# A change to a kernel

A Trainium2 kernel in raw Bass. Each change is traced through the code before it is run; then its result is given, and at the end why.

## The inputs

From the reference program:

~~~python
kernel_name = 'mk_flamingo_gated_d4_seqx_r8_5ba76f'
~~~

The reference program's inputs, by name, type and shape:

~~~text
x: float32 [32, 128, 128]
ctx_1024: float32 [32, 128, 128]
mask_BxS2_ff1: float32 [32, 128]
mask_Bx1xS2_bf1: bool [32, 1, 128]
mask_1x1xSxS2_ff0: float32 [1, 1, 128, 128]
mask_BxS2_ik0: int32 [32, 128]
g_xattn: float32 [4]
g_ffn: float32 [4]
L0_xattn_Wq: float32 [128, 128]
L0_xattn_bq: float32 [128]
L0_xattn_Wk: float32 [128, 128]
L0_xattn_bk: float32 [128]
L0_xattn_Wv: float32 [128, 128]
L0_xattn_bv: float32 [128]
L0_xattn_Wo: float32 [128, 128]
L0_xattn_bo: float32 [128]
L0_ffn_Wg: float32 [8, 128]
L0_ffn_bg: float32 [8]
L0_ffn_bias: float32 [8]
L0_ffn_W1: float32 [8, 512, 128]
L0_ffn_b1: float32 [8, 512]
L0_ffn_W2: float32 [8, 128, 512]
L0_ffn_b2: float32 [8, 128]
L0_ffn_Ws1: float32 [512, 128]
L0_ffn_bs1: float32 [512]
L0_ffn_Ws2: float32 [128, 512]
L0_ffn_bs2: float32 [128]
L1_xattn_wq: float32 [128, 128]
L1_xattn_wk: float32 [128, 128]
L1_xattn_wv: float32 [128, 128]
L1_xattn_ln_gamma: float32 [128]
L1_xattn_ln_beta: float32 [128]
L1_xattn_dense_w: float32 [128, 128]
L1_xattn_dense_b: float32 [128]
L1_ffn_Wr: float32 [128, 8]
L1_ffn_br: float32 [8]
L1_ffn_W1: float32 [8, 128, 256]
L1_ffn_b1: float32 [8, 256]
L1_ffn_W2: float32 [8, 256, 128]
L1_ffn_b2: float32 [8, 128]
L2_xattn_Wq: float32 [128, 128]
L2_xattn_bq: float32 [128]
L2_xattn_Wk: float32 [128, 128]
L2_xattn_bk: float32 [128]
L2_xattn_Wv: float32 [128, 128]
L2_xattn_bv: float32 [128]
L2_xattn_Wo: float32 [128, 128]
L2_xattn_bo: float32 [128]
L2_ffn_router_w: float32 [8, 128]
L2_ffn_w1: float32 [8, 128, 512]
L2_ffn_b1: float32 [8, 512]
L2_ffn_w2: float32 [8, 512, 128]
L2_ffn_b2: float32 [8, 128]
L3_xattn_Wq: float32 [128, 128]
L3_xattn_bq: float32 [128]
L3_xattn_Wk: float32 [128, 128]
L3_xattn_bk: float32 [128]
L3_xattn_Wv: float32 [128, 128]
L3_xattn_bv: float32 [128]
L3_xattn_Wo: float32 [128, 128]
L3_xattn_bo: float32 [128]
L3_ffn_w1: float32 [128, 512]
L3_ffn_b1: float32 [512]
L3_ffn_w2: float32 [512, 128]
L3_ffn_b2: float32 [128]
~~~

## The kernel

This version passes the check below. Parts that the changes do not touch are left out, as marked.

~~~python
import numpy as np
import concourse.bass as bass
from concourse import mybir
from contextlib import ExitStack
F32 = mybir.dt.float32
I32 = mybir.dt.int32
U8 = mybir.dt.uint8
ALU = mybir.AluOpType
ACT = mybir.ActivationFunctionType
AX = mybir.AxisListType.X
P = 128
D = 128
NB = 32
HEADS = 16
HD = D // HEADS
GROUPS = 4
PER = HEADS // GROUPS
# ... lines 18 to 21 left out
EPS = 1e-5
EPS_LN1 = 1e-6
EPS_K = 1e-6
NEG = 1e9
class Batch:
    def __init__(self, i, c):
        self.i, self.c = i, c
        self.n = i * 2 + c if not isinstance(i, int) else 2 * i + c
        self.slot = c % 2
        self.turn = i + c // 2
    def shift(self, k):
        return Batch(self.i, self.c + k)
def wait(eng, sem, value):
    if isinstance(value, int) and value <= 0:
# ... lines 36 to 50 stand in the diff
    return t[:, bass.ds(n * w, w)]
def moments(nc, dve, chain, base, stats, mean, var, total, gap):
    s = stats.rearrange("p (n c) -> p n c", c=6)
    nc.vector.tensor_tensor(mean, s[:, :, 1], s[:, :, 4], ALU.add)
    nc.vector.tensor_tensor(gap, s[:, :, 1], s[:, :, 4], ALU.subtract)
    nc.vector.tensor_tensor(total, s[:, :, 2], s[:, :, 5], ALU.add).then_inc(chain, 1)
    dve.wait_ge(chain, base + 1)
    nc.vector.tensor_scalar(mean, mean, 0.5, None, ALU.mult)
    nc.vector.scalar_tensor_tensor(out=gap, in0=gap, scalar=0.25, in1=gap, op0=ALU.mult, op1=ALU.mult).then_inc(chain, 1)
    dve.wait_ge(chain, base + 2)
    nc.vector.scalar_tensor_tensor(out=var, in0=total, scalar=1.0 / D, in1=gap, op0=ALU.mult, op1=ALU.add).then_inc(chain, 1)
    dve.wait_ge(chain, base + 3)
def rebuild_norm_scale(nc, sem, core, eps):
    chain, ready, root = sem("chain"), sem("var_ready"), sem("root_ready")
    done = sem("rstd_ready")
    with nc.Block() as block:
        @block.vector
        def _(dve):
            moments(nc, dve, chain, 0, core.stats[:], core.mean[:], core.var[:], core.half_sum[:], core.half_gap[:])
            nc.vector.tensor_scalar(core.rstd[:], core.var[:], eps, None, ALU.add).then_inc(ready, 1)
            dve.wait_ge(root, 1)
            nc.vector.reciprocal(core.rstd[:], core.root[:]).then_inc(done, 1)
            dve.wait_ge(done, 1)
        @block.scalar
        def _(act):
            act.wait_ge(ready, 1)
            nc.scalar.activation(core.root[:], core.rstd[:], ACT.Sqrt).then_inc(root, 1)
def softmax_attention(nc, sem, core, w, masked, src):
    ctx_in = [sem("ctx_in0"), sem("ctx_in1")]
    xn_ready = sem("xn_ready")
    xnT_ready, xnT_out = sem("xnT_ready"), sem("xnT_out")
    proj = sem("proj")
    q_out, k_out, v_out = sem("q_out"), sem("k_out"), sem("v_out")
    k_plain, bias_ready = sem("k_plain"), sem("bias_ready")
    scores, biased, top, shifted, expd = sem("scores"), sem("biased"), sem("top"), sem("shifted"), sem("expd")
    turned, probs_out, mixed = sem("turned"), sem("probs_out"), sem("mixed")
    recip, normed = sem("recip"), sem("normed")
    oT_ready, oT_out, y_ready = sem("oT_ready"), sem("oT_out"), sem("y_ready")
# ... lines 89 to 94 stand in the diff
            def load(b):
                wait(sp, proj, b.n - 1)
                sp.dma_start(core.ctxT[b.slot][:], core.ctxT_dram[bass.ds(b.n, 1) if not isinstance(b.n, int) else slice(b.n, b.n + 1)]
                             .rearrange("o d t -> d (o t)")).then_inc(ctx_in[b.slot], 16)
            load(Batch(0, 0))
            load(Batch(0, 1))
            with sp.Fori(0, (NB - 2) // 2) as i:
                for u in (0, 1):
# ... lines 103 to 253 stand in the diff
    proj, chain, var_ready, root_ready = sem("proj"), sem("chain"), sem("var_ready"), sem("root_ready")
    kv_in, kv_ready, qT_ready, qT_out, kv_out = sem("kv_in"), sem("kv_ready"), sem("qT_ready"), sem("qT_out"), sem("kv_out")
    att_ready, att_out, attT_ready, attT_out, y_ready = sem("att_ready"), sem("att_out"), sem("attT_ready"), sem("attT_out"), sem("y_ready")
    S, T, A, O = core.bankS, core.bankT, core.bankA, core.bankO
    B4 = BLOCK
    where = [S[0][:, 0:512], S[0][:, 512:1024], S[1][:, 0:512]]
    L = core.lin
    STEPS = 25
    with nc.Block() as block:
        @block.sync
        def _(sp):
            with sp.Fori(0, NB // B4) as r:
                wait(sp, proj, r)
                sp.dma_start(L.ctxT[:].rearrange("d (b t) -> d b t", b=B4),
                             core.ctxT_dram[bass.ds(r * B4, B4)].rearrange("b d t -> d b t")).then_inc(ctx_in, 16)
        @block.vector
        def _(dve):
            with dve.Fori(0, NB // B4) as r:
# ... lines 272 to 280 left out
                ins.then_inc(xn_ready, 1)
                dve.wait_ge(proj, r + 1)
# ... lines 283 to 289 left out
                nc.vector.tensor_scalar(L.var[:, 0:12], L.var[:, 0:12], EPS_LN1, None, ALU.add).then_inc(var_ready, 1)
# ... lines 291 to 310 left out
                for j in range(B4):
                    src = (A if j < 2 else O)[:, (j % 2) * 256:(j % 2) * 256 + 129]
# ... lines 313 to 339 left out
                dve.wait_ge(y_ready, r + 1)
# ... lines 341 to 348 left out
                nc.vector.tensor_scalar(L.var[:, 0:B4], L.var[:, 0:B4], EPS_LN1, None, ALU.add).then_inc(var_ready, 1)
# ... lines 350 to 357 left out
                xt = core.x[:, bass.ds(r * (B4 * D), B4 * D)]
# ... lines 359 to 365 left out
        def _(act):
            with act.Fori(0, NB // B4) as r:
                act.wait_ge(xnT_ready, r + 1)
                nc.scalar.activation(L.xnT[:], A[:, 0:512], ACT.Copy).then_inc(xnT_out, 1)
                act.wait_ge(var_ready, r * 2 + 1)
                nc.scalar.activation(L.root[:, 0:12], L.var[:, 0:12], ACT.Sqrt).then_inc(root_ready, 1)
                act.wait_ge(qT_ready, r + 1)
                nc.scalar.activation(L.qT[:], S[1][:, 512:1024], ACT.Copy).then_inc(qT_out, 1)
                act.wait_ge(attT_ready, r + 1)
                nc.scalar.activation(L.attT[:], A[:, 0:512], ACT.Copy).then_inc(attT_out, 1)
                act.wait_ge(var_ready, r * 2 + 2)
                nc.scalar.activation(L.root[:, 0:B4], L.var[:, 0:B4], ACT.Sqrt).then_inc(root_ready, 1)
        @block.tensor
        def _(pe):
            with pe.Fori(0, NB // B4) as r:
                pe.wait_ge(xn_ready, r + 1)
                for j in range(B4):
                    last = nc.tensor.transpose(A[:, j * P:(j + 1) * P], L.xn[:, j * D:(j + 1) * D], core.ident[:])
                last.then_inc(xnT_ready, 1)
                pe.wait_ge(ctx_in, r * 16 + 16)
                pe.wait_ge(xnT_out, r + 1)
# ... lines 387 to 389 left out
                last.then_inc(proj, 1)
# ... lines 391 to 411 left out
                last.then_inc(y_ready, 1)
def norm_and_route(nc, sem, core, w):
    xn_ready, xnT_ready, xnT_out, logit_ready, logit_out = (sem("xn_ready"), sem("xnT_ready"), sem("xnT_out"), sem("logit_ready"), sem("logit_out"))
    T, A = core.bankT, [core.bankA, core.bankO]
    routed = w.router is not None
    per = 2 if routed else 1
    with nc.Block() as block:
        @block.vector
        def _(dve):
            with dve.Fori(0, NB // 2) as i:
                for u in (0, 1):
                    n = Batch(i, u)
                    wait(dve, xnT_ready, n.n - 1) if u else wait(dve, xnT_ready, n.i * 2)
                    nc.vector.tensor_scalar(core.xn[u][:], tile_of(core.x, n.n), tile_of(core.mean, n.n, 1),
                                            tile_of(core.rstd, n.n, 1), ALU.subtract, ALU.mult).then_inc(xn_ready, 1)
                if routed:
                    for u in (0, 1):
                        n = Batch(i, u)
                        dve.wait_ge(logit_ready, n.n + 1)
                        nc.vector.tensor_tensor(tile_of(core.logits, n.n, E), A[u][:, 0:E], w.router_bias[:], ALU.add).then_inc(logit_out, 1)
        @block.scalar
        def _(act):
            with act.Fori(0, NB // 2) as i:
                for u in (0, 1):
                    n = Batch(i, u)
                    act.wait_ge(xnT_ready, n.n + 1)
                    if routed:
                        act.wait_ge(logit_ready, i * 2)
                        nc.scalar.activation(core.xnTs[u][:], T[u][:, 0:P], ACT.Copy).then_inc(xnT_out, 1)
                    nc.scalar.activation(tile_of(core.xnT, n.n), T[u][:, 0:P], ACT.Copy).then_inc(xnT_out, 1)
        @block.tensor
        def _(pe):
            with pe.Fori(0, NB // 2) as i:
                for u in (0, 1):
                    n = Batch(i, u)
                    pe.wait_ge(xn_ready, n.n + 1)
                    pe.wait_ge(xnT_out, i * (2 * per))
                    nc.tensor.transpose(T[u][:, 0:P], core.xn[u][:], core.ident[:]).then_inc(xnT_ready, 1)
                if routed:
                    for u in (0, 1):
                        n = Batch(i, u)
                        pe.wait_ge(xnT_out, n.n * 2 + 1)
                        pe.wait_ge(logit_out, i * 2)
                        nc.tensor.matmul(A[u][:, 0:E], core.xnTs[u][:], w.router[:], start=True, stop=True).then_inc(logit_ready, 1)
def route(nc, sem, core, kind, gate):
# ... lines 457 to 462 left out
    with nc.Block() as block:
        @block.vector
        def _(dve):
# ... lines 466 to 485 left out
            else:
                link(nc.vector.tensor_reduce(out=R.top[:], in_=v3(core.logits), op=ALU.max, axis=AX))
                nc.vector.tensor_tensor(v3(R.left), v3(core.logits), row(R.top), ALU.subtract).then_inc(act_in, 1)
# ... lines 489 to 511 left out
        def _(act):
            if kind == "top2":
                nc.scalar.activation(R.prob[:], core.logits[:], ACT.Sigmoid).then_inc(act_out, 1)
            else:
                act.wait_ge(act_in, 1)
                nc.scalar.activation(R.prob[:], R.left[:], ACT.Exp).then_inc(act_out, 1)
        @block.tensor
        def _(pe):
            if kind == "capacity":
                pe.wait_ge(rank_in, 1)
                nc.tensor.matmul(core.bankT[0][:, 0:N], core.upper[:], R.one[:], start=True, stop=True)
                nc.tensor.matmul(core.bankT[1][:, 0:N], core.ones[:], R.one[:], start=True, stop=True).then_inc(rank_ready, 1)
def feed_forward(nc, sem, core, w):
    hidden, hidden_out, y_ready, y_read, added, stats_new = (
        sem("hidden"), sem("hidden_out"), sem("y_ready"), sem("y_read"), sem("added"), sem("stats_new"))
    C, X = w.chunks, w.experts
# ... lines 528 to 533 left out
    with nc.Block() as block:
        @block.tensor
        def _(pe):
            with pe.Fori(0, NBLK // 2) as i:
                for j in range(2 * X + 1):
                    e, half = j % X, j // X
                    for c in range(C):
                        if j < 2 * X:
# ... lines 542 to 546 left out
                            nc.tensor.matmul(H[k % 2][:, 0:W], w.w1[:, (e * C + c) * P:(e * C + c + 1) * P],
                                             core.xnT[:, bass.ds(i * (2 * W) + half * W, W)], start=True, stop=True).then_inc(hidden, 1)
                        if j >= 1:
                            t = j - 1
                            f = t % X
                            if c == 0:
                                pe.wait_ge(hidden_out, i * (2 * X * C) + (t + 1) * C)
                                if t >= 2:
                                    pe.wait_ge(y_read, i * (2 * X) + t - 1)
                                else:
                                    pe.wait_ge(y_read, i * (2 * X))
# ... lines 558 to 561 left out
                            if c == C - 1:
                                last.then_inc(y_ready, 1)
        @block.scalar
        def _(act):
            with act.Fori(0, NBLK // 2) as i:
                for j in steps():
                    e = j % X
                    if j >= 2:
                        act.wait_ge(y_ready, i * (2 * X) + j - 1)
                    else:
                        act.wait_ge(y_ready, i * (2 * X))
                    for c in range(C):
                        k = j * C + c
                        act.wait_ge(hidden, i * (2 * X * C) + k + 1)
                        nc.scalar.activation(core.hidden[j % 2][:, c * W:(c + 1) * W], H[k % 2][:, 0:W], w.act,
                                             bias=w.b1[:, e * C + c:e * C + c + 1]).then_inc(hidden_out, 1)
        @block.vector
        def _(dve):
            with dve.Fori(0, NBLK // 2) as i:
                for j in steps():
                    e, half = j % X, j // X
                    dve.wait_ge(y_ready, i * (2 * X) + j + 1)
# ... lines 584 to 590 left out
                    for q in range(BLOCK):
                        xt = tile_of(core.x, tiles[q])
                        last = nc.vector.scalar_tensor_tensor(out=xt, in0=Y[j % 2][:, q * D:(q + 1) * D], scalar=weight(q), in1=xt,
                                                              op0=ALU.mult, op1=ALU.add)
                    last.then_inc(y_read, 1)
                    dve.wait_ge(y_read, i * (2 * X) + j + 1)
                    for q in range(BLOCK):
                        xt = tile_of(core.x, tiles[q])
# ... lines 599 to 601 left out
                    if e == X - 1:
# ... lines 603 to 606 left out
                        last.then_inc(stats_new, 1)
            dve.wait_ge(stats_new, NBLK)
class Named:
    pass
def program(nc, a, out):
    ctx = ExitStack()
    with ctx:
        phase = [""]
        def sb(name, cols, dt=F32):
            return ctx.enter_context(nc.sbuf_tensor(name, [P, cols], dt))
        taken = []
        def sem(name):
            taken.append(nc.alloc_semaphore(name=f"{phase[0]}_{name}"))
            return taken[-1]
        def give_back():
            with nc.Block() as block:
                @block.sync
                def _(sp):
                    for s in taken:
                        sp.sem_clear(s)
# ... lines 627 to 629 left out
        core = Named()
        core.ctxT_dram = a["ctxT"]
        core.bankA = ctx.enter_context(nc.psum_tensor("bankA", [P, 512], F32))
        core.bankS = [ctx.enter_context(nc.psum_tensor(f"bankS{h}", [P, 1024], F32)) for h in range(2)]
        core.bankT = [ctx.enter_context(nc.psum_tensor(f"bankT{h}", [P, 512], F32)) for h in range(2)]
        core.bankO = ctx.enter_context(nc.psum_tensor("bankO", [P, 512], F32))
        core.x = sb("x", NB * D)
        core.xnT = sb("xnT", NB * P)
        core.key_on = sb("key_on", NB * P)
        core.key_neg = sb("key_neg", NB * P)
        core.stats, core.rstd, core.root = sb("stats", NB * 6), sb("rstd", NB), sb("root", NB)
        core.mean, core.var, core.half_sum, core.half_gap, core.pause = sb("mean", NB), sb("var", NB), sb("half_sum", NB), sb("half_gap", NB), sb("pause", 1)
        core.gate = sb("gate", 8)
        core.ident, core.ones, core.upper = sb("ident", P), sb("ones", P), sb("upper", P)
        core.head_of4, core.own_block, core.own_head = sb("head_of4", PER * P), sb("own_block", D), sb("own_head", HEADS)
        core.perm, core.even16 = sb("perm", P), sb("even16", 2)
# ... lines 646 to 654 stand in the diff
        core.probs = [big[:, s * HEADS * P:(s + 1) * HEADS * P] for s in range(2)]
        core.probsT = [big[:, 2 * HEADS * P + s * PER * P:2 * HEADS * P + (s + 1) * PER * P] for s in range(2)]
        core.hidden = core.probs
        L = core.lin = Named()
        L.xn, L.xnT, L.qkv, L.vx, L.kvm, L.qT = cut(big, (512, 512, 1536, 4 * 129, 4 * 144, 512))
        lin = sb("lin", 3 * 512 + 72 + 36 + 12 + 12 + 12 + 64 + 64)
        L.ctxT, L.attT, L.y, L.stat6, L.mean, L.total, L.gap, L.var, L.root, L.rs, L.z, L.zr = cut(
            lin, (512, 512, 512, 72, 12, 12, 12, 12, 12, 12, 64, 64))
        L.twice, L.turned, L.part, L.att = core.key_on[:, 0:1024], core.key_on[:, 1024:2048], core.key_on[:, 2048:2560], core.key_on[:, 2560:3072]
        core.logits, core.weight = sb("logits", NB * E), sb("weight", NB * E)
        R = core.route = Named()
        R.prob, R.one, R.two, R.mark, R.left = (sb("route_" + name, NB * E) for name in ("prob", "one", "two", "mark", "left"))
        R.top, R.best = sb("route_top", NB), sb("route_best", NB)
# ... lines 668 to 672 left out
        first, chain, own1 = sem("first"), sem("chain"), sem("own1")
# ... lines 674 to 686 left out
        w.gate = 1
        w.wq, w.wk, w.wv, w.wd = (weight_tile(f"w{k}1", D, a[f"w{k}1"]) for k in "qkvd")
        w.gamma, w.beta, w.bd = (weight_tile(n, D, a[n].partition_broadcast(P)) for n in ("gamma", "beta", "bd1"))
        w.em = weight_tile("em", NB, a["em"])
        src = weight_tile("src", P, a["src"])
# ... lines 692 to 700 left out
        loads.append((ffn[0].router_bias[:], a["bg0"].partition_broadcast(P)))
        loads.append((extra[:], a["bias0"].partition_broadcast(P)))
        loads.append((ffn[1].router_bias[:], a["br1"].partition_broadcast(P)))
        loads.append((core.gate[:, 0:4], a["g_xattn"].partition_broadcast(P)))
        loads.append((core.gate[:, 4:8], a["g_ffn"].partition_broadcast(P)))
        loads.append((core.x[:].rearrange("p (n d) -> p n d", d=D), a["x"].rearrange("n p d -> p n d")))
        with nc.Block() as block:
            @block.sync
            def _(sp):
                for dst, s in loads:
                    sp.dma_start(dst, s).then_inc(loaded, 16)
                sp.wait_ge(loaded, 16 * len(loads))
            @block.gpsimd
# ... lines 714 to 720 stand in the diff
                pool.memset(core.head_of4[:], 1.0)
                pool.memset(core.own_block[:], 1.0)
                pool.memset(core.own_head[:], 1.0)
                pool.iota(core.countdown[:], pattern=[[0, NB], [-1, E]], base=E, channel_multiplier=0,
                          allow_small_or_imprecise_dtypes=True).then_inc(const0, 1)
                pool.wait_ge(const0, 1)
                pool.affine_select(out=core.ident[:], in_=core.ident[:], compare_op=ALU.not_equal, fill=1.0, base=0,
                                   pattern=[[-1, P]], channel_multiplier=1).then_inc(const1, 1)
                pv = core.perm[:].rearrange("p (h a) -> p h a", h=HEADS)
                pool.affine_select(out=pv, in_=pv, compare_op=ALU.not_equal, fill=1.0, base=0,
                                   pattern=[[-1, HEADS], [-HEADS, P // HEADS]], channel_multiplier=1).then_inc(const1, 1)
                pool.affine_select(out=core.upper[:], in_=core.ones[:], compare_op=ALU.is_ge, fill=0.0, base=0,
                                   pattern=[[1, P]], channel_multiplier=-1).then_inc(const1, 1)
# ... lines 734 to 741 left out
            def _(dve):
                dve.wait_ge(const2, 2)
                hs = core.own_head[:].rearrange("p (g s) -> p s g", s=PER)
                nc.vector.tensor_reduce(out=core.top[:, 0:PER], in_=hs, op=ALU.max, axis=AX).then_inc(chain, 1)
                nc.vector.tensor_reduce(out=core.even16[:], in_=core.own_head[:].rearrange("p (q r s) -> p r q s", r=2, s=2), op=ALU.max,
                                        axis=mybir.AxisListType.XY).then_inc(chain, 1)
                dve.wait_ge(chain, 1)
                nc.vector.tensor_tensor(core.head_of4[:].rearrange("p (s k) -> p s k", k=P), core.head_of4[:].rearrange("p (s k) -> p s k", k=P),
                                        core.top[:, 0:PER].rearrange("p (s o) -> p s o", o=1).to_broadcast([P, PER, P]), ALU.mult).then_inc(chain, 1)
                dve.wait_ge(loaded, 16 * len(loads))
                nc.vector.tensor_tensor(ffn[0].router_bias[:], ffn[0].router_bias[:], extra[:], ALU.add).then_inc(chain, 1)
                nc.vector.memset(ffn[2].router_bias[:], 0.0).then_inc(chain, 1)
                for l in (0, 2, 3):
                    nc.vector.tensor_scalar(W[l].bq[:], W[l].bq[:], float(HD) ** -0.5, None, ALU.mult).then_inc(chain, 1)
                with dve.Fori(0, NB) as n:
                    nc.vector.bn_stats(tile_of(core.stats, n, 6), tile_of(core.x, n)).then_inc(first, 1)
                dve.wait_ge(first, NB)
                dve.wait_ge(chain, 8)
            @block.scalar
            def _(act):
                act.wait_ge(loaded, 16 * len(loads))
                nc.scalar.activation(core.gate[:], core.gate[:], ACT.Tanh).then_inc(gate_done, 1)
        def load_weights(l):
# ... lines 765 to 770 left out
            with nc.Block() as block:
                @block.sync
                def _(sp):
                    for dst, s in parts:
                        sp.dma_start(dst, s).then_inc(landed, 16)
                    sp.wait_ge(landed, 16 * len(parts))
        def load_mask(l):
# ... lines 778 to 780 left out
            with nc.Block() as block:
                @block.sync
                def _(sp):
                    sp.dma_start(raw, a[f"mask{l}"].partition_broadcast(P)).then_inc(landed, 16)
                @block.vector
                def _(dve):
                    dve.wait_ge(landed, 16)
                    nc.vector.tensor_scalar(core.key_on[:], raw, 0.0, None, ALU.not_equal).then_inc(on, 1)
                    dve.wait_ge(on, 1)
                    nc.vector.tensor_scalar(core.key_neg[:], core.key_on[:], -1.0, NEG, ALU.add, ALU.mult).then_inc(neg, 1)
                    dve.wait_ge(neg, 1)
        for l in range(4):
# ... lines 793 to 800 left out
            else:
# ... lines 802 to 804 left out
                softmax_attention(nc, sem, core, W[l], l >= 2, src if l == 3 else None)
# ... lines 806 to 817 left out
        with nc.Block() as block:
            @block.sync
            def _(sp):
                sp.dma_start(out.rearrange("n p d -> p n d"), core.x[:].rearrange("p (n d) -> p n d", d=D)).then_inc(stored, 16)
                sp.wait_ge(stored, 16)
# ... lines 823 to 825 left out
def linear_attention_setup(nc, sem, core):
    done = sem("ones_column")
    with nc.Block() as block:
        @block.vector
        def _(dve):
            nc.vector.memset(core.lin.vx[:], 1.0).then_inc(done, 1)
            dve.wait_ge(done, 1)
def laid_out(inputs):
# ... lines 834 to 849 left out
    def first(m):
# ... lines 851 to 854 left out
    def bias(m):
# ... lines 856 to 883 left out
~~~

## The check

Each version is built for the chip and then run in the instruction-level simulator with its race detector on. The run must end, and the outputs must be finite and agree with the reference within bounds. A version can fail by a data race, a semaphore race, a deadlock, NaN or inf, wrong values, a read of memory that it has not written, or a refusal by the build. The simulator fills memory that was never written with NaN and refuses most reads of bytes that still belong to an earlier tile.

## Change 1, to the kernel above

~~~diff
--- before.py
+++ after.py
@@ -36,15 +36,15 @@
         return
     eng.wait_ge(sem, value)
 def pipelined(eng, step):
-    step(Batch(0, -1), False, False, True)
-    step(Batch(0, 0), False, True, True)
-    step(Batch(0, 1), True, True, True)
-    step(Batch(0, 2), True, True, True)
-    with eng.Fori(0, (NB - 4) // 2) as i:
+    for c in range(-2, 4):
+        step(Batch(0, c))
+    with eng.Fori(0, (NB - 6) // 2) as i:
         for u in (0, 1):
-            step(Batch(i, 3 + u), True, True, True)
-    step(Batch(0, NB - 1), True, True, False)
-    step(Batch(0, NB), True, False, False)
+            step(Batch(i, 4 + u))
+    for c in range(NB - 2, NB + 2):
+        step(Batch(0, c))
+def exists(b):
+    return not isinstance(b.n, int) or 0 <= b.n < NB
 def tile_of(t, n, w=D):
     if isinstance(n, int):
         return t[:, n * w:(n + 1) * w]
@@ -89,6 +89,7 @@
     y_read, x_new, stats_new = sem("y_read"), sem("x_new"), sem("stats_new")
     A, S, T, O = core.bankA, core.bankS, core.bankT, core.bankO
     q_norm = float(HD) ** -0.5
+    heads8 = lambda a: a.rearrange("p (h k) -> p h k", k=P)
     with nc.Block() as block:
         @block.sync
         def _(sp):
@@ -103,151 +104,184 @@
                     load(Batch(i, 2 + u))
         @block.vector
         def _(dve):
-            def step(b, back, middle, front):
-                n, c = b.shift(1), b.shift(-1)
-                if front:
-                    wait(dve, xnT_ready, n.n - 1)
-                    nc.vector.tensor_scalar(core.xn[n.slot][:], tile_of(core.x, n.n), tile_of(core.mean, n.n, 1),
-                                            tile_of(core.rstd, n.n, 1), ALU.subtract, ALU.mult).then_inc(xn_ready, 1)
-                if middle and masked:
+            def norm_x(n):
+                wait(dve, xnT_ready, n.n - 1)
+                nc.vector.tensor_scalar(core.xn[n.slot][:], tile_of(core.x, n.n), tile_of(core.mean, n.n, 1),
+                                        tile_of(core.rstd, n.n, 1), ALU.subtract, ALU.mult).then_inc(xn_ready, 1)
+            def norm_o(n):
+                o = O[:, 0:HEADS * (HD + 1)].rearrange("p (h c) -> p h c", c=HD + 1)
+                wait(dve, mixed, n.n * 4 + 4)
+                nc.vector.reciprocal(core.recip[:], o[:, :, HD]).then_inc(recip, 1)
+                wait(dve, recip, n.n + 1)
+                wait(dve, oT_ready, n.n)
+                nc.vector.tensor_tensor(core.o[:].rearrange("p (h c) -> p h c", c=HD), o[:, :, 0:HD],
+                                        core.recip[:].rearrange("p (h o) -> p h o", o=1).to_broadcast([P, HEADS, HD]), ALU.mult).then_inc(normed, 1)
+            def keys_values(n):
+                wait(dve, proj, n.n + 1)
+                wait(dve, scores, n.n * 2 - 2)
+                kz = core.kz[n.slot][:].rearrange("p (s k) -> p s k", k=P)
+                ms = core.head_of4[:].rearrange("p (s k) -> p s k", k=P)
+                if masked:
+                    nc.vector.scalar_tensor_tensor(out=core.k[:], in0=T[0][:, 0:P], scalar=w.bk[:, 0:1],
+                                                   in1=tile_of(core.key_on, n.n), op0=ALU.add, op1=ALU.mult).then_inc(k_plain, 1)
+                    wait(dve, k_plain, n.n + 1)
+                    nc.vector.tensor_tensor(kz, core.k[:].rearrange("p (o k) -> p o k", o=1).to_broadcast([P, PER, P]),
+                                            ms, ALU.mult).then_inc(k_out, 1)
+                else:
+                    nc.vector.scalar_tensor_tensor(out=kz, in0=T[0][:, 0:P].rearrange("p (o k) -> p o k", o=1).to_broadcast([P, PER, P]),
+                                                   scalar=w.bk[:, 0:1], in1=ms, op0=ALU.add, op1=ALU.mult).then_inc(k_out, 1)
+                wait(dve, mixed, n.n * 4 - 4)
+                nc.vector.tensor_tensor(core.v[n.slot][:].rearrange("p (h c) -> p h c", c=HD + 1)[:, :, 0:HD],
+                                        T[0][:, P:2 * P].rearrange("p (h c) -> p h c", c=HD),
+                                        w.bv[:].rearrange("p (h c) -> p h c", c=HD), ALU.add).then_inc(v_out, 1)
+            def softmax(n, hf):
+                if hf == 0 and masked:
                     if src is None:
-                        nc.vector.tensor_copy(core.bias[:], tile_of(core.key_neg, b.n)).then_inc(bias_ready, 1)
+                        nc.vector.tensor_copy(core.bias[:], tile_of(core.key_neg, n.n)).then_inc(bias_ready, 1)
                     else:
-                        nc.vector.tensor_tensor(core.bias[:], tile_of(core.key_neg, b.n), src[:], ALU.add).then_inc(bias_ready, 1)
-                    wait(dve, bias_ready, b.n + 1)
-                if middle:
-                    for hf in range(2):
-                        wait(dve, scores, b.n * 2 + hf + 1)
-                        wait(dve, turned, b.n * 4 - 4)
-                        half = core.probs[b.slot][:, hf * 1024:(hf + 1) * 1024]
-                        source = S[hf][:]
-                        if masked:
-                            nc.vector.tensor_tensor(half.rearrange("p (h k) -> p h k", k=P), source.rearrange("p (h k) -> p h k", k=P),
-                                                    core.bias[:].rearrange("p (o k) -> p o k", o=1).to_broadcast([P, 8, P]), ALU.add).then_inc(biased, 1)
-                            wait(dve, biased, b.n * 2 + hf + 1)
-                            source = half
-                        m = core.top[:, hf * 8:hf * 8 + 8]
-                        nc.vector.tensor_reduce(out=m, in_=source.rearrange("p (h k) -> p h k", k=P), op=ALU.max,
-                                                axis=AX).then_inc(top, 1)
-                        wait(dve, top, b.n * 2 + hf + 1)
-                        nc.vector.tensor_tensor(half.rearrange("p (h k) -> p h k", k=P), source.rearrange("p (h k) -> p h k", k=P),
-                                                m.rearrange("p (h o) -> p h o", o=1).to_broadcast([P, 8, P]), ALU.subtract).then_inc(shifted, 1)
-                if back:
-                    o = O[:, 0:HEADS * (HD + 1)].rearrange("p (h c) -> p h c", c=HD + 1)
-                    wait(dve, mixed, c.n * 4 + 4)
-                    nc.vector.reciprocal(core.recip[:], o[:, :, HD]).then_inc(recip, 1)
-                    wait(dve, recip, c.n + 1)
-                    wait(dve, oT_ready, c.n)
-                    nc.vector.tensor_tensor(core.o[:].rearrange("p (h c) -> p h c", c=HD), o[:, :, 0:HD],
-                                            core.recip[:].rearrange("p (h o) -> p h o", o=1).to_broadcast([P, HEADS, HD]), ALU.mult).then_inc(normed, 1)
-                if front:
-                    wait(dve, proj, n.n + 1)
-                    wait(dve, scores, n.n * 2)
-                    kz = core.kz[:].rearrange("p (s k) -> p s k", k=P)
-                    ms = core.head_of4[:].rearrange("p (s k) -> p s k", k=P)
-                    if masked:
-                        nc.vector.scalar_tensor_tensor(out=core.k[:], in0=A[:, 256:384], scalar=w.bk[:, 0:1],
-                                                       in1=tile_of(core.key_on, n.n), op0=ALU.add, op1=ALU.mult).then_inc(k_plain, 1)
-                        wait(dve, k_plain, n.n + 1)
-                        nc.vector.tensor_tensor(kz, core.k[:].rearrange("p (o k) -> p o k", o=1).to_broadcast([P, PER, P]),
-                                                ms, ALU.mult).then_inc(k_out, 1)
-                    else:
-                        nc.vector.scalar_tensor_tensor(out=kz, in0=A[:, 256:384].rearrange("p (o k) -> p o k", o=1).to_broadcast([P, PER, P]),
-                                                       scalar=w.bk[:, 0:1], in1=ms, op0=ALU.add, op1=ALU.mult).then_inc(k_out, 1)
-                    wait(dve, mixed, n.n * 4 - 4)
-                    nc.vector.tensor_tensor(core.v[n.slot][:].rearrange("p (h c) -> p h c", c=HD + 1)[:, :, 0:HD],
-                                            A[:, 384:512].rearrange("p (h c) -> p h c", c=HD),
-                                            w.bv[:].rearrange("p (h c) -> p h c", c=HD), ALU.add).then_inc(v_out, 1)
-                if back:
-                    xt = tile_of(core.x, c.n)
-                    wait(dve, x_new, c.n)
-                    wait(dve, y_ready, c.n + 1)
-                    nc.vector.tensor_tensor(core.y[:], O[:, 384:512], w.bo[:], ALU.add).then_inc(y_read, 1)
-                    wait(dve, y_read, c.n + 1)
-                    nc.vector.scalar_tensor_tensor(out=xt, in0=core.y[:], scalar=core.gate[:, w.gate:w.gate + 1], in1=xt,
-                                                   op0=ALU.mult, op1=ALU.add).then_inc(x_new, 1)
-                    if not (isinstance(c.n, int) and c.n == 0):
-                        nc.vector.bn_stats(tile_of(core.stats, c.n - 1, 6), tile_of(core.x, c.n - 1)).then_inc(stats_new, 1)
+                        nc.vector.tensor_tensor(core.bias[:], tile_of(core.key_neg, n.n), src[:], ALU.add).then_inc(bias_ready, 1)
+                    wait(dve, bias_ready, n.n + 1)
+                wait(dve, scores, n.n * 2 + hf + 1)
+                wait(dve, turned, n.n * 4 - 4)
+                half = core.probs[n.slot][:, hf * 1024:(hf + 1) * 1024]
+                source = S[hf][:]
+                if masked:
+                    nc.vector.tensor_tensor(heads8(half), heads8(source), core.bias[:].rearrange("p (o k) -> p o k", o=1).to_broadcast([P, 8, P]),
+                                            ALU.add).then_inc(biased, 1)
+                    wait(dve, biased, n.n * 2 + hf + 1)
+                    source = half
+                m = core.top[:, hf * 8:hf * 8 + 8]
+                nc.vector.tensor_reduce(out=m, in_=heads8(source), op=ALU.max, axis=AX).then_inc(top, 1)
+                wait(dve, top, n.n * 2 + hf + 1)
+                nc.vector.tensor_tensor(heads8(half), heads8(source), m.rearrange("p (h o) -> p h o", o=1).to_broadcast([P, 8, P]),
+                                        ALU.subtract).then_inc(shifted, 1)
+            def add_to_x(n):
+                xt = tile_of(core.x, n.n)
+                wait(dve, x_new, n.n)
+                wait(dve, y_ready, n.n + 1)
+                nc.vector.tensor_tensor(core.y[:], O[:, 384:512], w.bo[:], ALU.add).then_inc(y_read, 1)
+                wait(dve, y_read, n.n + 1)
+                nc.vector.scalar_tensor_tensor(out=xt, in0=core.y[:], scalar=core.gate[:, w.gate:w.gate + 1], in1=xt,
+                                               op0=ALU.mult, op1=ALU.add).then_inc(x_new, 1)
+                if not (isinstance(n.n, int) and n.n == 0):
+                    nc.vector.bn_stats(tile_of(core.stats, n.n - 1, 6), tile_of(core.x, n.n - 1)).then_inc(stats_new, 1)
+            def step(b):
+                if exists(b.shift(2)):
+                    norm_x(b.shift(2))
+                if exists(b.shift(-2)):
+                    norm_o(b.shift(-2))
+                if exists(b.shift(1)):
+                    keys_values(b.shift(1))
+                if exists(b):
+                    softmax(b, 0)
+                if exists(b.shift(-2)):
+                    add_to_x(b.shift(-2))
+                if exists(b):
+                    softmax(b, 1)
             pipelined(dve, step)
             dve.wait_ge(x_new, NB)
             nc.vector.bn_stats(tile_of(core.stats, NB - 1, 6), tile_of(core.x, NB - 1)).then_inc(stats_new, 1)
             dve.wait_ge(stats_new, NB)
         @block.scalar
         def _(act):
-            def step(b, back, middle, front):
-                n, c = b.shift(1), b.shift(-1)
-                if back:
+            def step(b):
+                first, n, c, o = b.shift(2), b.shift(1), b.shift(-1), b.shift(-2)
+                if exists(n):
+                    wait(act, proj, n.n + 1)
+                    wait(act, scores, n.n * 2 - 2)
+                    if exists(first):
+                        wait(act, xnT_ready, first.n + 1)
+                    for g in range(GROUPS):
+                        r = slice(32 * g, 32 * g + 32)
+                        nc.scalar.activation(core.qz[n.slot][r, g * P:(g + 1) * P], A[r, 128:256], ACT.Identity,
+                                             bias=w.bq[r, 0:1], scale=q_norm).then_inc(q_out, 1)
+                if exists(first):
+                    wait(act, xnT_ready, first.n + 1)
+                    wait(act, proj, first.n - 1)
+                    nc.scalar.activation(core.xnTs[first.slot][:], A[:, 0:128], ACT.Copy).then_inc(xnT_out, 1)
+                if exists(o):
+                    wait(act, oT_ready, o.n + 1)
+                    wait(act, y_ready, o.n)
+                    nc.scalar.activation(core.oT[:], A[:, 256:384], ACT.Copy).then_inc(oT_out, 1)
+                if exists(c):
                     for g in range(GROUPS):
                         wait(act, turned, c.n * 4 + g + 1)
                         wait(act, mixed, c.n * 4 + g - 1)
                         nc.scalar.activation(core.probsT[g % 2][:], T[g % 2][:], ACT.Copy).then_inc(probs_out, 1)
-                if front:
-                    wait(act, xnT_ready, n.n + 1)
-                    nc.scalar.activation(core.xnT1[:], A[:, 0:128], ACT.Copy).then_inc(xnT_out, 1)
-                if back:
-                    wait(act, oT_ready, c.n + 1)
-                    nc.scalar.activation(core.oT[:], O[:, 256:384], ACT.Copy).then_inc(oT_out, 1)
-                if middle:
+                if exists(b):
                     for hf in range(2):
                         wait(act, shifted, b.n * 2 + hf + 1)
                         half = core.probs[b.slot][:, hf * 1024:(hf + 1) * 1024]
                         nc.scalar.activation(half, half, ACT.Exp).then_inc(expd, 1)
-                if front:
-                    wait(act, v_out, n.n + 1)
-                    wait(act, scores, n.n * 2)
-                    for g in range(GROUPS):
-                        r = slice(32 * g, 32 * g + 32)
-                        nc.scalar.activation(core.qz[r, g * P:(g + 1) * P], A[r, 128:256], ACT.Identity,
-                                             bias=w.bq[r, 0:1], scale=q_norm).then_inc(q_out, 1)
             pipelined(act, step)
         @block.tensor
         def _(pe):
-            def step(b, back, middle, front):
-                n, c = b.shift(1), b.shift(-1)
-                if middle:
-                    wait(pe, q_out, b.n * 4 + 4)
-                    wait(pe, k_out, b.n + 1)
-                    for hf in range(2):
-                        wait(pe, shifted, b.n * 2 + hf - 1)
-                        for g in (2 * hf, 2 * hf + 1):
-                            last = nc.tensor.matmul(S[hf][:, (g % 2) * 512:(g % 2) * 512 + 512], core.qz[:, g * P:(g + 1) * P],
-                                                    core.kz[:], start=True, stop=True)
-                        last.then_inc(scores, 1)
-                def turn(g):
-                    wait(pe, expd, c.n * 2 + g // 2 + 1)
-                    wait(pe, probs_out, c.n * 4 + g - 1)
-                    for s in range(PER):
-                        h = g * PER + s
-                        last = nc.tensor.transpose(T[g % 2][:, s * P:(s + 1) * P], core.probs[c.slot][:, h * P:(h + 1) * P], core.ident[:])
-                    last.then_inc(turned, 1)
-                def mix(g):
-                    wait(pe, probs_out, c.n * 4 + g + 1)
-                    for s in range(PER):
-                        h = g * PER + s
-                        last = nc.tensor.matmul(O[:, h * 9:h * 9 + 9], core.probsT[g % 2][:, s * P:(s + 1) * P],
-                                                core.v[c.slot][:, h * 9:h * 9 + 9], start=True, stop=True)
-                    last.then_inc(mixed, 1)
-                if back:
-                    wait(pe, v_out, c.n + 1)
-                    wait(pe, y_read, c.n)
-                    turn(0), turn(1), mix(0), turn(2), mix(1), turn(3), mix(2), mix(3)
-                if front:
-                    wait(pe, q_out, n.n * 4)
-                    wait(pe, v_out, n.n)
-                    wait(pe, xn_ready, n.n + 1)
-                    nc.tensor.transpose(A[:, 0:128], core.xn[n.slot][:], core.ident[:]).then_inc(xnT_ready, 1)
-                if back:
-                    wait(pe, normed, c.n + 1)
-                    nc.tensor.transpose(O[:, 256:384], core.o[:], core.ident[:]).then_inc(oT_ready, 1)
-                if front:
-                    wait(pe, ctx_in[n.slot], (n.turn + 1) * 16)
-                    wait(pe, xnT_out, n.n + 1)
-                    nc.tensor.matmul(A[:, 128:256], w.wq[:], core.xnT1[:], start=True, stop=True)
-                    nc.tensor.matmul(A[:, 256:384], w.wk[:], core.ctxT[n.slot][:], start=True, stop=True)
-                    nc.tensor.matmul(A[:, 384:512], core.ctxT[n.slot][:], w.wv[:], start=True, stop=True).then_inc(proj, 1)
-                if back:
-                    wait(pe, oT_out, c.n + 1)
+            def project(n):
+                wait(pe, ctx_in[n.slot], (n.turn + 1) * 16)
+                wait(pe, xnT_out, n.n + 1)
+                wait(pe, oT_out, n.n - 3)
+                wait(pe, probs_out, n.n * 4 - 8)
+                nc.tensor.matmul(A[:, 128:256], w.wq[:], core.xnTs[n.slot][:], start=True, stop=True)
+                nc.tensor.matmul(T[0][:, 0:P], w.wk[:], core.ctxT[n.slot][:], start=True, stop=True)
+                nc.tensor.matmul(T[0][:, P:2 * P], core.ctxT[n.slot][:], w.wv[:], start=True, stop=True).then_inc(proj, 1)
+            def turn_x(n):
+                wait(pe, xn_ready, n.n + 1)
+                wait(pe, oT_out, n.n - 4)
+                wait(pe, q_out, n.n * 4 - 4)
+                nc.tensor.transpose(A[:, 0:128], core.xn[n.slot][:], core.ident[:]).then_inc(xnT_ready, 1)
+            def score(n, g):
+                if g == 0:
+                    wait(pe, q_out, n.n * 4 + 4)
+                    wait(pe, k_out, n.n + 1)
+                if g % 2 == 0:
+                    wait(pe, shifted, n.n * 2 + g // 2 - 1)
+                last = nc.tensor.matmul(S[g // 2][:, (g % 2) * 512:(g % 2) * 512 + 512], core.qz[n.slot][:, g * P:(g + 1) * P],
+                                        core.kz[n.slot][:], start=True, stop=True)
+                if g % 2:
+                    last.then_inc(scores, 1)
+            def turn(n, g):
+                if g == 0:
+                    wait(pe, v_out, n.n + 3 if exists(n.shift(2)) else NB)
+                wait(pe, expd, n.n * 2 + g // 2 + 1)
+                wait(pe, probs_out, n.n * 4 + g - 1)
+                for s in range(PER):
+                    h = g * PER + s
+                    last = nc.tensor.transpose(T[g % 2][:, s * P:(s + 1) * P], core.probs[n.slot][:, h * P:(h + 1) * P], core.ident[:])
+                last.then_inc(turned, 1)
+            def mix(n, g):
+                wait(pe, probs_out, n.n * 4 + g + 1)
+                if g == 0:
+                    wait(pe, y_read, n.n)
+                for s in range(PER):
+                    h = g * PER + s
+                    last = nc.tensor.matmul(O[:, h * 9:h * 9 + 9], core.probsT[g % 2][:, s * P:(s + 1) * P],
+                                            core.v[n.slot][:, h * 9:h * 9 + 9], start=True, stop=True)
+                last.then_inc(mixed, 1)
+            def step(b):
+                first, n, c, o = b.shift(2), b.shift(1), b.shift(-1), b.shift(-2)
+                if exists(n):
+                    project(n)
+                if exists(first):
+                    turn_x(first)
+                if exists(b):
+                    score(b, 0)
+                    score(b, 1)
+                if exists(o):
+                    wait(pe, normed, o.n + 1)
+                    if exists(n):
+                        wait(pe, q_out, n.n * 4 + 4)
+                    if exists(first):
+                        wait(pe, xnT_out, first.n + 1)
+                    nc.tensor.transpose(A[:, 256:384], core.o[:], core.ident[:]).then_inc(oT_ready, 1)
+                if exists(b):
+                    score(b, 2)
+                if exists(o):
+                    wait(pe, oT_out, o.n + 1)
                     nc.tensor.matmul(O[:, 384:512], core.oT[:], w.wo[:], start=True, stop=True).then_inc(y_ready, 1)
+                if exists(b):
+                    score(b, 3)
+                if exists(c):
+                    turn(c, 0), turn(c, 1), mix(c, 0), turn(c, 2), mix(c, 1), turn(c, 3), mix(c, 2), mix(c, 3)
             pipelined(pe, step)
 def linear_attention(nc, sem, core, w):
     ctx_in, xn_ready, xnT_ready, xnT_out = sem("ctx_in"), sem("xn_ready"), sem("xnT_ready"), sem("xnT_out")
@@ -646,9 +680,10 @@
         core.countdown = sb("countdown", NB * E)
         core.ctxT = [sb(f"ctxT{s}", P) for s in range(2)]
         core.xn = [sb(f"xn{s}", D) for s in range(2)]
-        core.xnT1, core.bias, core.top, core.recip = sb("xnT1", P), sb("bias", P), sb("top", HEADS), sb("recip", HEADS)
+        core.bias, core.top, core.recip = sb("bias", P), sb("top", HEADS), sb("recip", HEADS)
         core.xnTs = [sb(f"xnTs{s}", P) for s in range(2)]
-        core.k, core.kz, core.qz = sb("k", P), sb("kz", PER * P), sb("qz", GROUPS * P)
+        core.k = sb("k", P)
+        core.kz, core.qz = [sb(f"kz{s}", PER * P) for s in range(2)], [sb(f"qz{s}", GROUPS * P) for s in range(2)]
         core.v = [sb(f"v{s}", HEADS * (HD + 1)) for s in range(2)]
         core.o, core.oT, core.y = sb("o", D), sb("oT", P), sb("y", D)
         big = sb("big", 2 * HEADS * P + 2 * PER * P)
@@ -714,7 +749,8 @@
             def _(pool):
                 pool.memset(core.ones[:], 1.0)
                 pool.memset(core.ident[:], 0.0)
-                pool.memset(core.qz[:], 0.0)
+                pool.memset(core.qz[0][:], 0.0)
+                pool.memset(core.qz[1][:], 0.0)
                 pool.memset(core.perm[:], 0.0)
                 pool.memset(core.v[0][:], 1.0)
                 pool.memset(core.v[1][:], 1.0)
~~~

### Trace

1. The diff, in order.
 - `pipelined`: steps c = -2..3, a loop of (32-6)/2 = 13 trips over batches 4+u, then c = 30..33. `exists` replaces the three flags.
 - `heads8`: a view helper.
 - Vector body: `norm_x`, `norm_o`, `keys_values`, `softmax`, `add_to_x`. K and V are now read from `T[0][:, 0:256]`, and `kz` is slotted.
 - Scalar body: `qz` slotted, `xnTs` replaces `xnT1`, and the oT copy reads `A[:, 256:384]`.
 - Tensor body: `project`, `turn_x`, `score`, `turn`, `mix`, with new waits on `oT_out`, `probs_out`, `v_out`.
 - Buffers: `xnT1` dropped, `kz` and `qz` doubled.
 - Pool: both `qz` tiles are memset.

2. Batch coverage. The prologue covers -2..3. The loop's first trip gives 4 and 5, a middle trip i = 6 gives 16 and 17, and the last trip i = 12 gives 28 and 29. The tail covers 30..33. With register n, `exists` is true, and the shifts in the loop reach from 2 to 31, all real batches. Slots come from `c % 2`, and 2i does not change parity. Indices hold.

3. Growth and new names. Two extra tiles of 512 fp32 add 4096 B per partition, and `xnT1` gives back 512 B, so growth is 3584 B. The full total includes left-out allocations and cannot be formed. The zero blocks of `qz` are written by `pool.memset(core.qz[0][:], 0.0)` and its twin for slot 1. `xnTs` existed already, and the Scalar copy writes each slot before `project` waits `xnT_out, n.n + 1`.

4. Bank A: does any PE write meet a Scalar read? In step b, `project(b+1)` waits `xnT_out` b+2 and `oT_out` b-2, which end the reads of step b-1. `turn_x(b+2)` waits `q_out` 4b+4, the q reads of batch b. Scalar reads q of b+1 only after `proj` b+2 and `xnT_ready` b+3, hence after both PE writes. The transpose into `A[:, 256:384]` waits `q_out, n.n * 4 + 4` and `xnT_out, first.n + 1`. For b = 4 these are `xnT_out` 6, `oT_out` 2, `q_out` 20, then 24 and `xnT_out` 7. At b = 30 `first` is absent, and the transpose still waits `q_out` 128. Vector no longer reads A. Bank A closes.

5. Bank O. `norm_o(b-2)` reads it after `mixed` 4(b-2)+4. PE waits `normed` b-1 before the transpose, and the y matmul follows. `mix(b-1, 0)` waits `y_read` b-1, so Vector's read of y for b-2 is over before O is written again. Closed.

6. The S banks and the slotted operands. `score(n, 0)` waits `shifted` 2n-1, the first half of n-1, and `score(n, 2)` waits 2n. The `kz` and `qz` writes for n wait `scores` 2n-2, which ends the reads of n-2 in the same slot. `xn` for n waits `xnT_ready` n-1, so the transpose of n-2 is done. Closed.

7. Bank T[0] is now shared by K/V and the probability transposes. `project(b+1)` waits `probs_out` 4(b+1)-8 = 4(b-1), all four copies of b-2. In the other direction, `turn` must not overwrite K/V before Vector reads them: `wait(pe, v_out, n.n + 3 if exists(n.shift(2)) else NB)`. For c = b-1 this asks for `v_out` b+2, the V write of batch b+1. That prevents a race on the bank. Can that V write always be reached?

8. The writer is `keys_values(n)`. Before V it has `wait(dve, mixed, n.n * 4 - 4)`. The reason is visible: `core.v` has two slots, and batch n overwrites the V that the mix of n-2 reads. The value 4n-4 = 4(n-2)+4 means all four mixes of n-2. With n = b+1 this is `mixed` 4b, the complete mix of b-1.

9. Small numbers at b = -2..0.
 - Step -2: norm and transpose of batch 0.
 - Step -1: `project(0)`, `turn_x(1)`; `keys_values(0)` waits `mixed` -4, skipped, and `v_out` becomes 1.
 - Step 0: `project(1)`, `turn_x(2)`, scores of 0; `keys_values(1)` waits `mixed` 0, skipped, and `v_out` becomes 2. `softmax(0)` brings `shifted` to 2, and exp brings `expd` to 2.
 Nothing blocks up to here.

10. Step 1 on PE: `project(2)` (its `probs_out` value is 0), `turn_x(3)` with `q_out` 8, and the scores of batch 1. The score waits `q_out` 8, `k_out` 2, `shifted` 1 and 2 are all met. There is no o, since b-2 = -1. Next comes `turn(c, 0)` with c = 0: `exists(n.shift(2))` is true, so PE waits `v_out` >= 3. The value is 2.

11. Step 1 on Vector: `norm_x(3)`, then `keys_values(2)`. `proj` 3 and `scores` 2 are met, and `kz[0]` is written. Then comes `mixed` >= 2*4-4 = 4, and the value is 0. The V write with the third `v_out` increment stands behind this wait.

12. Could another instruction supply either count? `mixed` is incremented only by `last.then_inc(mixed, 1)` in `mix`, and `mix(c, 0)` stands in the PE stream after `turn(c, 0)`. `v_out` is incremented only in `keys_values`. Scalar in step 1 stops at `turned` 1 for its `probsT` copy, also behind the blocked turn. PE waits for Vector's V(2), Vector waits for PE's mix(0), and each wait precedes the other's increment on its own queue. The old flow had no such loop: its turn waited `v_out, c.n + 1`, one batch for c = 0.

13. Is the cycle timing dependent? No. Both waits are unconditional and lie in the Python-unrolled prologue. Masked and unmasked calls share them, since the V tail is outside the `if masked`. The Trainium skill's hang page names an unsatisfiable set of semaphore waits as a usual cause of kernel-level hangs, and this is one.

14. Could another failure come earlier? The accesses before step 1 were covered in steps 4 to 7. The K read in the unmasked form has its own `k_out` increment and precedes the V add on Vector. Its bank would be overwritten only by the blocked turn, so it never matters. The new matmuls stay within one bank, and Vector takes one PSUM tensor per instruction. The forecast is a certain deadlock in the first softmax attention call, with PE on `v_out` 3 and Vector on `mixed` 4. The unformed space total is only a small residual risk.

Verdict before the run: it deadlocks (chance of passing: 2 in 100).

### Result

The version failed with a data race.

~~~text
PsumBankConflict: PSUM bank conflict (core 0): PE WRITE(bankT0) and the earlier DVE READ(bankT0) both use PSUM bank 5, partitions 0-31, and nothing orders them: the earlier instruction is DVE instruction #52 and engine PE is only synchronized with DVE instructions through #50.
Prior Instruction I-269 : DVE TensorTensor out=[dt.float32@v0_set:[[144, 128], [9, 16], [1, 8]]] in=[dt.float32@bankT0_set+128:[[512, 128], [1, 128]], dt.float32@bv0_set:[[128, 128], [1, 128]]] op=AluOpType.add  update:S[att0_v_out]++1
Current Instruction I-897 :  PE Matmult out=[dt.float32@bankT0_set:[[512, 128], [1, 128]]] in=[dt.float32@ctxT1_set:[[128, 128], [1, 128]], dt.float32@wk0_set:[[128, 128], [1, 128]]] start_tensor_calc=True stop_tensor_calc=True tile_size=(128, 128) tile_position=(0, 0) 
~~~

## Trying a fix

The message sets PE's K matmul into bankT0 with ctxT1 (`project(1)`) against DVE #52, the V add into v0 (`keys_values(0)`); PE knows DVE only through #50. In step 0 `project(1)` has `probs_out` -4 and waits for no `v_out`; the first `turn` comes in step 1. Moving K and V to `T[0]` without that wait set it off; `project(n)` needs `v_out` n. Steps 10 to 12 hold too: `turn(0, 0)` needs `v_out` 3, while V(2) stands behind `mixed` 4. Reading the bank must be separated from refilling `core.v`. Columns of `core.xnT`, idle in the printed attention code, can hold V; a later copy waits for `mixed`, and `mix` waits for that copy. Lowering turn's wait would let it overwrite unread V.

~~~diff
--- before.py
+++ after.py
@@ -82,4 +82,5 @@
     proj = sem("proj")
     q_out, k_out, v_out = sem("q_out"), sem("k_out"), sem("v_out")
+    v_kept = sem("v_kept")
     k_plain, bias_ready = sem("k_plain"), sem("bias_ready")
     scores, biased, top, shifted, expd = sem("scores"), sem("biased"), sem("top"), sem("shifted"), sem("expd")
@@ -131,8 +132,10 @@
                     nc.vector.scalar_tensor_tensor(out=kz, in0=T[0][:, 0:P].rearrange("p (o k) -> p o k", o=1).to_broadcast([P, PER, P]),
                                                    scalar=w.bk[:, 0:1], in1=ms, op0=ALU.add, op1=ALU.mult).then_inc(k_out, 1)
+                nc.vector.tensor_tensor(tile_of(core.xnT, n.n), T[0][:, P:2 * P], w.bv[:], ALU.add).then_inc(v_out, 1)
+            def keep_v(n):
+                wait(dve, v_out, n.n + 1)
                 wait(dve, mixed, n.n * 4 - 4)
-                nc.vector.tensor_tensor(core.v[n.slot][:].rearrange("p (h c) -> p h c", c=HD + 1)[:, :, 0:HD],
-                                        T[0][:, P:2 * P].rearrange("p (h c) -> p h c", c=HD),
-                                        w.bv[:].rearrange("p (h c) -> p h c", c=HD), ALU.add).then_inc(v_out, 1)
+                nc.vector.tensor_copy(core.v[n.slot][:].rearrange("p (h c) -> p h c", c=HD + 1)[:, :, 0:HD],
+                                      tile_of(core.xnT, n.n).rearrange("p (h c) -> p h c", c=HD)).then_inc(v_kept, 1)
             def softmax(n, hf):
                 if hf == 0 and masked:
@@ -171,4 +174,6 @@
                 if exists(b.shift(-2)):
                     norm_o(b.shift(-2))
+                if exists(b):
+                    keep_v(b)
                 if exists(b.shift(1)):
                     keys_values(b.shift(1))
@@ -222,4 +227,5 @@
                 wait(pe, oT_out, n.n - 3)
                 wait(pe, probs_out, n.n * 4 - 8)
+                wait(pe, v_out, n.n)
                 nc.tensor.matmul(A[:, 128:256], w.wq[:], core.xnTs[n.slot][:], start=True, stop=True)
                 nc.tensor.matmul(T[0][:, 0:P], w.wk[:], core.ctxT[n.slot][:], start=True, stop=True)
@@ -253,4 +259,5 @@
                 if g == 0:
                     wait(pe, y_read, n.n)
+                    wait(pe, v_kept, n.n + 1)
                 for s in range(PER):
                     h = g * PER + s
~~~

`project(1)` now waits for V(0), and V(2) can leave bank T[0] before `turn(0, 0)`. In step b the copy of V(b) asks for `mixed` 4b-4, which PE reaches in step b-1, so neither wait closes a cycle. No space is added. The remaining risks are a left-out alias of `core.xnT`, the rearranged dynamic slice, one more semaphore, and a second bank race in the rewritten pipeline. Traced counts elsewhere match, so passing is likely. Chance of passing: 83 in 100.

The patched version passed the check.

The run confirms that the two parts of the patch, the wait in `project` and the V path through `core.xnT`, pass together; no run tested either part alone, and the patched version was not run on a chip. The patch cures the race and removes the printed cycle. `project` stays ahead and `kz` and `qz` stay slotted. The price is one more Vector instruction per batch, `keep_v`. That `core.xnT` is idle was read from printed lines; the pass agrees with it.

## Why change 1 failed

The deciding rule is on the Trainium skill's PSUM page: two engines on one bank and quadrant must be ordered. Before the change, K and V lay in bank A, and PE executed `wait(pe, v_out, n.n)` before touching that bank again. That wait also covers K, which precedes V on Vector's strict FIFO.

On a chip, an overlap raises `PSUM_COLLISION` with wrong reads, and a late read may get batch 1's data. So a chip can be harmed (not run).

The trace in hindsight. Step 7 went wrong. It named T[0] as shared by K/V and the probability transposes, then tested only `project` against the copies of `probsT` and `turn` against Vector's reads. It left out `project(n)` against the reads of batch n-1. Step 14 then claimed "Its bank would be overwritten only by the blocked turn", which is false: `project(1)` overwrites it in step 0, before any turn. Its sentence that the accesses before step 1 were covered in steps 4 to 7 is false for the same reason, and so the deadlock was forecast as the first failure. The gap lies in the prologue: `project(1)` and `project(2)` lack the wait, while from `project(3)` on the `v_out` wait of the turn before it on PE's queue already covers the reads of batch n-1. Listing the waits of `project` for n = 1 and looking among them for `v_out` would have shown the gap. The deleted `wait(pe, v_out, n.n)` was another sign.

The cycle of steps 10 to 12 is in the printed code, but the race comes a step earlier, so no run shows the hang. The patched version does not have it: V(2) goes to `core.xnT` without waiting for `mixed`, so `v_out` 3 can be reached. `keep_v(2)` takes over the wait on `mixed` 4 one step later, and `mix` waits for `v_kept`.

To carry over. When matmul outputs move to another PSUM bank, check each write there against every earlier access of that bank by another engine, starting with the prologue batches whose wait values are zero or negative, and list the waits deleted with the old placement.
